# A change to a kernel

A Trainium2 kernel in raw Bass. Each change is traced through the code before it is run; then its result is given, and at the end why.

## The inputs

The reference program's inputs, by name, type and shape:

~~~text
L0_attn_h_t: float32 [8, 1024, 256]
L0_attn_W_DQ: float32 [256, 32]
L0_attn_b_DQ: float32 [32]
L0_attn_W_UQ: float32 [32, 1024]
L0_attn_b_UQ: float32 [1024]
L0_attn_W_DKV: float32 [256, 32]
L0_attn_b_DKV: float32 [32]
L0_attn_W_UK: float32 [32, 1024]
L0_attn_b_UK: float32 [1024]
L0_attn_W_UV: float32 [32, 1024]
L0_attn_b_UV: float32 [1024]
L0_attn_W_QR: float32 [32, 256]
L0_attn_b_QR: float32 [256]
L0_attn_W_KR: float32 [256, 32]
L0_attn_b_KR: float32 [32]
L0_attn_W_O: float32 [1024, 256]
L0_attn_b_O: float32 [256]
L0_ffn_g_info: float32 [12, 2, 256]
L0_ffn_W_qkv: float32 [256, 768]
L0_ffn_W_proj: float32 [256, 256]
L0_ffn_b_proj: float32 [256]
~~~

## The kernel

This version passes the check below. Parts that the changes do not touch are left out, as marked.

~~~python
import concourse.bass as bass
from concourse import mybir
from contextlib import ExitStack
F32 = mybir.dt.float32
F32R = mybir.dt.float32r
ALU = mybir.AluOpType
ACT = mybir.ActivationFunctionType
AX = mybir.AxisListType
B, S, D = 8, 1024, 256
HA, CA, DK = 8, 32, 128
HB, DB, REG = 16, 16, 5
P = 128
NC = S // P
HALF = S // 2
KD = D // P
QA_, QB_ = HA // 4, HB // 4
GA, GB = 2 * QA_, 2 * QB_
GROUPS = GA + GB
BIG = float(2.0 ** 60)
SCALE_A = float((DK + CA) ** -0.5)
SCALE_B = float(DB ** -0.5)
EPS = 1e-5
PART_K, PART_Q = (0, 0, 1), (0, 1, 0)
A_DIMS = 3 * CA
A_MAX_ROWS = A_DIMS + 2
A_ROWS = A_MAX_ROWS + 2 * HA
B_DIMS = 3 * DB
B_MAX_ROWS = B_DIMS + 2
B_ROWS = B_MAX_ROWS + 2
STEPS_A, STEPS_B = GA * NC, GB * NC
STEPS = STEPS_A + STEPS_B
PARTS = 4
STORES = ("cq", "qk0", "kt0", "kb", "qk1", "kt1", "qk2", "qk3")
RING = 4
# ... lines 35 to 41 stand in the diff
def max_units(kind, g):
    return [("m" + kind, g, a, c, kh, e) for c in range(4) for a in range(2) for kh in range(2) for e in range(2)]
def heads_of(kind, g):
    return (g // 2, g % 2) if kind == "a" else (g % QB_, g // QB_)
def pass_batch(b):
    more = b + 1 < B
    q = [("q", b, c) for c in range(NC)]
    s = [("x", b + 2)] if b + 2 < B else []
    s += [("lat", b, 0), ("lat", b, 1)] + ([("ln", b + 1)] if more else []) + (q[:2] if more else q)
    s += [("root", b + 1)] if more else [("cosroot", 6)]
    s += [("qk0", b, 0), ("qk0", b, 1), ("cq", b)]
    s += [("inv", b + 1)] if more else []
    s += [("first",)] if b == 1 else []
    s += [("cosroot", b - 2)] if b in (2, 4, 6) else []
    s += [("kt0", b, 0), ("kt0", b, 1)] + (q[2:4] if more else []) + [("kb", b, 0), ("kb", b, 1)]
    s += [("va", b), ("qk1", b, 0), ("qk1", b, 1)]
    s += [("v", b, c) for c in range(4)]
    s += [] if more else [("draw",)]
    s += [("kt1", b, 0), ("kt1", b, 1)] + (q[4:6] if more else [])
    s += [("t", b + 1, 0)] if more else []
    s += [("qk2", b, 0), ("qk2", b, 1)] + [("v", b, c) for c in range(4, NC)]
    s += [("t", b + 1, 1)] + q[6:] if more else [("mt", 0), ("mt", 1)]
    s += [("qk3", b, 0), ("qk3", b, 1)]
    lo = {2: 0, 4: 2, 6: 4, 7: 6}.get(b)
    if lo is not None:
        at = s.index(("kt0", b, 0) if more else ("qk0", b, 0))
        for part in range(COS_PARTS):
            s.insert(at + 1 + 2 * part, ("cos", lo, part))
    return s
def pass_jobs():
    extra = []
    for g in range(GA):
        units = max_units("a", g)
        extra += units[:2] + ([("fa", "a", g - 1)] if g else []) + units[2:]
    pairs = [extra[i:i + 2] for i in range(0, len(extra), 2)]
    out = [("t", 0, 0), ("t", 0, 1)]
    for b in range(B):
        jobs = pass_batch(b)
        if b >= 2:
            n = len(pairs) // (B - 2)
            mine = pairs[(b - 2) * n:(b - 1) * n] if b + 1 < B else pairs[(b - 2) * n:]
            if b + 1 == B:
                jobs.insert(len(jobs) - 4, ("fa", "a", GA - 1))
            for i in reversed(range(len(mine))):
                at = 3 + i * (len(jobs) - (4 if b + 1 < B else 10)) // len(mine)
# ... lines 87 to 153 stand in the diff
        of = 2 if len(slots) == STEPS_B and RV_AT <= k < RV_AT + NC // 2 else 3
        out += [(j, of) for part in step for j in part if j[0] != "rv" or j[1] == 0]
    return out
def index(jobs, used=(0, 0, 0, 0)):
    used, at, turn = list(used), {}, 0
    for j, of in jobs:
        bank = 2 if j[0] == "rv" else turn % of
        at[j] = bank, used[bank]
        used[bank] += 1
        turn = turn if j[0] == "rv" else bank + 1
    return at, tuple(used)
def less(a, b):
    return tuple(x - y for x, y in zip(a, b))
TAIL = [("po", c) for c in range(4, NC)]
PASS = pass_jobs()
# ... lines 169 to 174 stand in the diff
LOOP = less(U_A, R0)
R1 = tuple(x + (B - 1) * y for x, y in zip(R0, LOOP))
AT_LAST, U_LAST = index(banks(JOBS_LAST), R1)
AT_TAIL, _ = index([(j, 3) for j in TAIL], U_LAST)
class Spot:
    def __init__(self, at, b=None):
        (self.bank, self.fixed), self.b = at, b
    def before(self):
        return self.fixed if self.b is None else self.b * LOOP[self.bank] + self.fixed
    def upto(self):
        return self.fixed + 1 if self.b is None else self.b * LOOP[self.bank] + (self.fixed + 1)
def pass_spot(job):
    return Spot(AT_PASS[job])
def a_spot(n, b, job):
    return Spot(AT_A0[job]) if b is None else Spot(AT_A[job], b)
def b_spot(b, last, job):
    return Spot(AT_LAST[job]) if last else Spot(AT_B[job], b)
def dn_spot(n, i):
    if i + 1 < QUADS:
        return a_spot(n, n - 1 if n else None, ("dn", i))
    return b_spot(n, n + 1 == B, ("dn", i))
def tail_spot(job):
# ... lines 197 to 209 left out
def program(nc, ctx, io, out):
# ... lines 211 to 217 left out
        return nc.dram_tensor(name, shape, F32, kind="Internal").ap()
# ... lines 219 to 235 left out
    KA = sb("KA", [P, HA, S], F32R)
    QA = sb("QA", [P, S], F32R)
# ... lines 238 to 243 left out
    XR = sb("XR", [P, NC // 2, D])
    OA = sb("OA", [P, QA_, S])
    OB = sb("OB", [P, PACK, S])
    OS = sb("OS", [P, HALF])
# ... lines 248 to 303 left out
    n2, dots, root, newton = [take(NH) for _ in range(4)]
# ... lines 305 to 339 left out
    st_out = [sem(f"st_out{i}") for i in range(RING)]
    va_out = [sem(f"va_out{i}") for i in range(2)]
    vb_out = sem("vb_out")
# ... lines 343 to 371 left out
    sha_in = sem("sha_in")
    shb_in = sem("shb_in")
# ... lines 374 to 387 left out
    NUSE = len(STORES) // RING
    LD_C, LD_A, LD_B, LD_Z = 4 * 16, 3 * 16, 16 * 16, 6 * 16
    def wait_apart(eng, what, count):
        eng.wait_ge(what, count)
        eng.sem_inc(passed, 1)
# ... lines 393 to 397 left out
    def ring_of(b, name):
        f = STORES.index(name)
        return f % RING, 16 * (NUSE * b + f // RING)
    block = ctx.enter_context(nc.Block())
    @block.sync
    def _(sp):
# ... lines 404 to 429 left out
        for h in range(HA):
            row = A_MAX_ROWS + 8 * (h // 4) + h % 4
            for w in range(2):
                sp.dma_start(KA[row + 4 * w:row + 4 * w + 1, h, :].bitcast(F32), one_row[0:1, :]).then_inc(sel_in, 16)
# ... lines 434 to 437 left out
        def store(b, name):
# ... lines 439 to 442 left out
            sp.dma_start(dst.rearrange("t p s -> p t s"), ring[buf][0:store_rows(name)]).then_inc(st_out[buf], 16)
        def stored(b, name):
            buf, base = ring_of(b, name)
            wait_apart(sp, st_out[buf], base + 16)
        def load_c(n):
            for i, part in enumerate(PART_Q):
                sp.dma_start(QA[CA * i:CA * i + CA].bitcast(F32), cq_d[n, part]).then_inc(ld_c, 16)
        def load_kb(n):
            sp.dma_start(KA[A_DIMS:A_MAX_ROWS].bitcast(F32), kb_d[n]).then_inc(ld_c, 16)
        def load_va(n):
            sp.dma_start(VA[:, :, :], va_d[n].rearrange("p (c i) -> p c i", c=NC)).then_inc(ld_va, 16)
        def load_vb(n):
            sp.dma_start(VB[:, :, :, :].rearrange("p c h d -> p (c h d)"), vb_d[n]).then_inc(ld_vb, 16)
        def load_a(n, q):
            for i, part in enumerate(PART_K):
                sp.dma_start(KA[CA * i:CA * i + CA, 4 * q:4 * q + 4].bitcast(F32),
                             kt_d[n, q, part].rearrange("(h i) s -> i h s", i=CA)).then_inc(ld_a[q], 16)
        def load_b(n, q):
            for side, dst, parts in ((0, QB, PART_Q), (1, KB, PART_K)):
                for e in range(2):
                    for i, part in enumerate(parts):
                        src = qk_d[n, q, part, 64 * side:64 * side + 64].rearrange("(a e d) s -> e d a s", a=2, e=2)
                        rows = slice(64 * e + DB * i, 64 * e + DB * i + DB)
                        sp.dma_start(dst[rows, 2 * q:2 * q + 2].bitcast(F32), src[e]).then_inc(ld_b[q], 16)
                    src = mask_rows[1 - side, :, n, :].unsqueeze(1).to_broadcast([2, 2, S])
                    rows = slice(64 * e + B_DIMS, 64 * e + B_MAX_ROWS)
                    sp.dma_start(dst[rows, 2 * q:2 * q + 2].bitcast(F32), src).then_inc(ld_b[q], 16)
        def shift(n, kind, g, spot):
            at = n * GROUPS + (g if kind == "a" else GA + g)
            slot = g % 2
            q, hf = heads_of(kind, g)
            cols = slice(hf * HALF, (hf + 1) * HALF)
            wait_apart(sp, m_free[spot.bank], spot.upto())
            sp.dma_start(sh_d[slot].rearrange("w p i -> p w i"), sh[:, :, :]).then_inc(sh_out, 16)
            wait_apart(sp, sh_out, at * 16 + 16)
            if kind == "a":
                row = A_MAX_ROWS + 8 * q
                sp.dma_start(QA[row:row + 8, cols].bitcast(F32),
                             sh_d[slot].rearrange("w (h c) i -> (w h) (c i)", h=4)).then_inc(sha_in, 16)
            else:
                src = sh_d[slot].rearrange("w (e a c) i -> e w a (c i)", e=2, a=2)
                for e in range(2):
                    rows = slice(64 * e + B_MAX_ROWS, 64 * e + B_ROWS)
                    sp.dma_start(QB[rows, 2 * q:2 * q + 2, cols].bitcast(F32), src[e]).then_inc(shb_in, 16)
        def dens(n, kind, g):
            at = n * GROUPS + (g if kind == "a" else GA + g)
            slot = g % 2
            q, hf = heads_of(kind, g)
            cols = slice(hf * HALF, (hf + 1) * HALF)
            if kind == "a":
                for i in (2 * g, 2 * g + 1):
                    spot = dn_spot(n, i)
                    wait_apart(sp, m_free[spot.bank], spot.upto())
                sp.dma_start(den_d[slot].rearrange("w h s -> h w s"), DEN[0:P:32, :, :]).then_inc(den_out, 16)
                wait_apart(sp, den_out, at * 16 + 16)
                sp.dma_start(RC[:, slot, :, :], den_d[slot].rearrange("w h (r c) -> (h r) w c", c=16)
                             ).then_inc(rc_in, 16)
            else:
                wait_apart(sp, o_free, at + 1)
                src = OS[0:P:32, :] if q % 2 else OB[DB:P:32, q // 2, cols]
                sp.dma_start(den_d[slot, 0], src).then_inc(den_out, 16)
                wait_apart(sp, den_out, at * 16 + 16)
                sp.dma_start(RC[:, slot, 0, :], den_d[slot, 0].rearrange("h (r c) -> (h r) c", c=16)
                             ).then_inc(rc_in, 16)
        def recs(n, kind, g):
            at = n * GROUPS + (g if kind == "a" else GA + g)
            slot = g % 2
            wait_apart(sp, rc_done, at + 1)
            to = rec_d[slot] if kind == "a" else recb_d[slot, :, slot, :]
            sp.dma_start(to.rearrange("h (r c) -> h r c", c=16), RC[:, slot, 0, :]).then_inc(rec_out, 16)
            wait_apart(sp, rec_out, at * 16 + 16)
            if at >= 2:
                wait_apart(sp, o_done, at - 1)
            if kind == "a":
                src = rec_d[slot].unsqueeze(1).to_broadcast([4, 32, HALF])
            else:
                src = recb_d[slot].rearrange("h w s -> (h w) s").unsqueeze(1).to_broadcast([8, 16, HALF])
            sp.dma_start(RB[:, slot, :], src).then_inc(rb_in[slot], 16)
        def load_residual(b, f):
            wait_apart(sp, out_done, PRIMED + b * 32 + f * 16)
            sp.dma_start(XR[:, :, :], io["x"][b, f * HALF:(f + 1) * HALF, :].rearrange("(c p) d -> p c d", p=P)
                         ).then_inc(xr_in, 16)
# ... lines 525 to 529 left out
        def freed(b, q):
            wait_apart(sp, e_done, b * (2 * STEPS) + 2 * (STEPS_A + NC * (QB_ + q + 1)))
        def load_z(b):
# ... lines 533 to 535 left out
            for e in range(2):
# ... lines 537 to 540 left out
                for w in range(2):
                    to, of = lo + B_DIMS + w, lo + B_DIMS + 1 - w
                    sp.dma_start(dst[to:to + 1], src[of:of + 1]).then_inc(z_in, 16)
        def passing(j):
# ... lines 545 to 548 left out
            elif kind == "first":
                wait_apart(sp, sel_in, 2 * HA * 16)
                wait_apart(sp, zeros_in, 2 * 16)
                wait_apart(sp, ones_out, 16)
                for name in ("cq", "kt0", "kb", "kt1"):
                    stored(0, name)
                load_c(0)
                load_a(0, 0)
                load_kb(0)
                load_a(0, 1)
                wait_apart(sp, va_out[0], 16)
                load_va(0)
            elif kind == "cq":
                wait_apart(sp, cq_split, j[1] + 1)
                store(j[1], kind)
            elif kind in STORES and j[2] == 1:
                spot = pass_spot(j)
                wait_apart(sp, m_free[spot.bank], spot.upto())
                store(j[1], kind)
            elif kind == "va":
                b, spot = j[1], pass_spot(j)
                wait_apart(sp, m_free[spot.bank], spot.upto())
                sp.dma_start(va_d[b], VAs[:, b % 2, :]).then_inc(va_out[b % 2], 16)
            elif kind == "v" and j[2] == NC - 1:
                spot = pass_spot(j)
                wait_apart(sp, m_free[spot.bank], spot.upto())
                sp.dma_start(vb_d[j[1]], VB[:, :, :, :].rearrange("p c h d -> p (c h d)")).then_inc(vb_out, 16)
            elif kind == "fa":
                if j[2]:
                    wait_apart(sp, sha_in, j[2] * 16)
                shift(0, "a", j[2], pass_spot(j))
        prime(sp, out_done)
        for j in PASS:
            passing(j)
        def masks_out():
            for f in range(2):
                spot = pass_spot(("mt", f))
                wait_apart(sp, m_free[spot.bank], spot.upto())
            for s in range(2):
                sp.dma_start(mask_d[s], mask_f[:, s, :]).then_inc(mask_out, 16)
            wait_apart(sp, mask_out, 32)
            for e in range(2):
                sp.dma_start(KB[64 * e + B_MAX_ROWS:64 * e + 64, :, :].bitcast(F32),
# ... lines 592 to 665 stand in the diff
            a_steps(b + 1, b, True)
        b_steps(B - 1, True)
        dens(B - 1, "b", GB - 1)
        recs(B - 1, "b", GB - 1)
        store_out(B - 1, 1, [tail_spot(("po", c)) for c in range(4, NC)])
        wait_apart(sp, out_done, PRIMED + B * 32)
    @block.gpsimd
    def _(pool):
        nc.gpsimd.memset(ident[:, :], 0.0).then_inc(ident_in, 1)
        pool.wait_ge(ident_in, 1)
        nc.gpsimd.affine_select(out=ident[:, :], in_=ident[:, :], compare_op=ALU.not_equal, fill=1.0, base=0,
                                pattern=[[-1, P]], channel_multiplier=1).then_inc(const_ready, 1)
        fills = [(one_row[:, :], 1.0), (zero[:, :], 0.0), (KA[96:P].bitcast(F32), 0.0), (latT[96:97, :], 1.0),
                 (ones32[:, :], 1.0), (VB[:, :, :, :], 1.0), (QA[96:P, :].bitcast(F32), 1.0)]
        pool.wait_ge(const_ready, 1)
        for i, (where, value) in enumerate(fills):
            nc.gpsimd.memset(where, value).then_inc(filled, 1)
            pool.wait_ge(filled, i + 1)
        def normalise(b):
            i = b % 2
            pool.wait_ge(inv_done, b + 1)
            if b >= 2:
# ... lines 688 to 693 left out
        def split_cq(b):
# ... lines 695 to 698 left out
            if base:
                pool.wait_ge(st_out[buf], base)
# ... lines 701 to 713 left out
        def add_four(n, i, t):
# ... lines 715 to 722 left out
            wait_apart(pool, e_done, n * (2 * STEPS) + (2 * k + 2))
            nc.gpsimd.tensor_tensor(four, probs(k - 1) if t == 1 else four, probs(k), ALU.add).then_inc(summed, 1)
        def residual(b, f):
            part = XR[:, :, :]
            wait_apart(pool, xr_in, b * 32 + f * 16 + 16)
            nc.gpsimd.tensor_tensor(part, part, cst[:, :].unsqueeze(1).to_broadcast([P, 4, D]), ALU.add
                                    ).then_inc(xr_ready, 1)
        def scale(n, kind, g):
            at = n * GROUPS + (g if kind == "a" else GA + g)
# ... lines 732 to 734 left out
            wait_apart(pool, rb_in[slot], n * (GROUPS * 8) + ((g if kind == "a" else GA + g) // 2 * 16 + 16))
            wait_apart(pool, o_free, at + 1)
            if kind == "b" and q % 2:
                part, dst = OS[:, :], OB[:, q // 2, cols]
                nc.gpsimd.tensor_tensor(part, part, RB[:, slot, :], ALU.mult).then_inc(scaled, 1)
                wait_apart(pool, scaled, n * 4 + (g // 2 + 1))
                wait_apart(pool, o_done, n * GROUPS + (GA + g))
                nc.gpsimd.tensor_tensor(dst, dst, part, ALU.add).then_inc(o_done, 1)
# ... lines 743 to 745 left out
        def a_steps(n, b, before):
            for i in range(QUADS):
                add_four(n, i, 1)
                if i % 2 == 0:
                    if i >= 4:
                        scale(n, "a", i // 2 - 2)
                    elif before:
                        scale(b, "b", GB - 2 + i // 2)
                add_four(n, i, 2)
                add_four(n, i, 3)
                if not before and i == 3:
                    pool.wait_ge(st_out[3], NUSE * B * 16)
                    nc.gpsimd.memset(Z[:, :].bitcast(F32), 0.0).then_inc(z_clear, 1)
        def b_steps(b, last):
            n = b + 1
            residual(b, 0)
            for g in range(GB):
                if g < 2:
                    scale(b, "a", GA - 2 + g)
# ... lines 765 to 772 left out
        scale(B - 1, "b", GB - 2)
        scale(B - 1, "b", GB - 1)
    @block.scalar
    def _(act):
        def passing(j):
            kind = j[0]
            if kind == "t":
                _, b, f = j
# ... lines 781 to 790 left out
            elif kind == "q":
                _, b, c = j
# ... lines 793 to 800 left out
            elif kind in STORES and kind != "cq":
                _, b, hf = j
                spot, rows = pass_spot(j), store_rows(kind)
                buf, base = ring_of(b, kind)
                if hf == 0 and base:
                    act.wait_ge(st_out[buf], base)
# ... lines 807 to 809 left out
            elif kind == "v":
                _, b, c = j
# ... lines 812 to 814 left out
                elif c == 0:
                    act.wait_ge(vb_out, b * 16)
# ... lines 817 to 819 left out
            elif kind == "va":
                b, spot = j[1], pass_spot(j)
                if b >= 2:
                    act.wait_ge(va_out[b % 2], b // 2 * 16)
# ... lines 824 to 832 left out
        def exps(n, k, kind):
            step = n * STEPS + k
            if step >= 4:
                act.wait_ge(pv_done, step - 3)
                if 4 <= k < STEPS_A + 4:
                    j = k - 4
                    act.wait_ge(summed, n * (3 * QUADS) + (3 * (j // 4) + max(0, j % 4 - 1) + 1))
            for pair in range(2):
                act.wait_ge(s_full, n * (2 * STEPS) + (2 * k + pair + 1))
                nc.scalar.activation(probs(k)[:, 2 * pair:2 * pair + 2, :],
                                     Sg[pair][:, :].rearrange("p (j s) -> p j s", j=2), ACT.Exp,
                                     scale=SCALE_A if kind == "a" else SCALE_B).then_inc(e_done, 1)
        def take_out(n, kind, g):
            at = GA + g if kind == "b" else g
            q, hf = heads_of(kind, g)
            cols = slice(hf * HALF, (hf + 1) * HALF)
            act.wait_ge(pv_done, n * STEPS + NC * (at + 1))
            if kind == "a":
                nc.scalar.activation(OA[:, q, cols], O[:, :], ACT.Copy).then_inc(o_free, 1)
            elif q % 2:
                if g > 1:
                    act.wait_ge(o_done, n * GROUPS + (at - 1))
# ... lines 855 to 857 left out
        def take_dens(n, i):
            spot, at = dn_spot(n, i), n * GROUPS + i // 2
            if i % 2 == 0 and (n or i):
                last = at - 1 if i else (n - 1) * GROUPS + (GA - 1)
# ... lines 862 to 864 left out
        def a_steps(n, b, before):
            for k in range(STEPS_A):
                exps(n, k, "a")
                if k == 0 and before:
                    take_out(b, "b", GB - 1)
# ... lines 870 to 873 left out
        def b_steps(b, last):
            for k in range(STEPS_B):
                exps(b, STEPS_A + k, "b")
                if k == 0:
                    take_out(b, "a", GA - 1)
# ... lines 879 to 882 left out
                if k in (RS_AT, RS_AT + 1):
                    hf, spot = k - RS_AT, b_spot(b, last, ("rs", k - RS_AT))
# ... lines 885 to 887 left out
                if k == RT_AT - 2:
# ... lines 889 to 891 left out
                if k in (RT_AT, RT_AT + 1):
                    hf, spot = k - RT_AT, b_spot(b, last, ("rt", k - RT_AT))
# ... lines 894 to 901 left out
        take_out(B - 1, "b", GB - 1)
    @block.tensor
    def _(pe):
        mm = nc.tensor.matmul
        def passing(j):
            kind = j[0]
            if kind == "t":
                _, b, f = j
# ... lines 910 to 921 left out
            if kind in ("ma", "fa", "mt"):
                job(j, spot, 0, None)
                return
            if spot.fixed:
                pe.wait_ge(m_free[spot.bank], spot.before())
            m, b = M4[spot.bank], j[1]
            if kind in ("lat", "qk0", "qk1", "qk2", "qk3"):
# ... lines 929 to 936 left out
                for k in range(KD):
                    done = mm(m[0:rows, :], w[:, k, :], xnT[b % 2][:, k, hf * HALF:(hf + 1) * HALF],
                              start=(k == 0), stop=(k == KD - 1))
            elif kind in ("kt0", "kt1", "kb"):
# ... lines 941 to 944 left out
                done = mm(m[0:store_rows(kind), :], lhs, latT[0:97, hf * HALF:(hf + 1) * HALF], start=True, stop=True)
# ... lines 946 to 949 left out
            elif kind == "q":
                for k in range(KD):
                    done = mm(m[:, 0:D + HB], xnT[b % 2][:, k, j[2] * P:(j[2] + 1) * P], wq_x[:, k, :],
                              start=(k == 0), stop=(k == KD - 1))
            elif kind == "v":
                for k in range(KD):
                    done = mm(m[:, 0:D], xnT[b % 2][:, k, j[2] * P:(j[2] + 1) * P], Wqkv[:, k, 2 * D:3 * D],
                              start=(k == 0), stop=(k == KD - 1))
            done.then_inc(m_full[spot.bank], 1)
        def job(j, spot, n, b, last_batch=False):
# ... lines 960 to 962 left out
            elif not (spot.b is None and spot.fixed == 0):
                pe.wait_ge(m_free[spot.bank], spot.before())
            m = M4[spot.bank]
            if kind in ("ma", "mb"):
                _, g, a, c, kh, e = j
# ... lines 968 to 971 left out
                if kind == "ma":
# ... lines 973 to 975 left out
                    done = mm(m[:, :], QA[0:A_MAX_ROWS, at:at + P], KA[0:A_MAX_ROWS, 4 * q + 2 * a + e, keys],
                              start=True, stop=True)
                else:
# ... lines 979 to 981 left out
                    done = mm(m[:, :], QB[rows, 2 * q + a, at:at + P], KB[rows, 2 * q + a, keys],
                              start=True, stop=True)
            elif kind == "fa":
                pe.wait_ge(nm_ready, n * GROUPS + ((j[2] if j[1] == "a" else GA + j[2]) + 1))
# ... lines 986 to 990 left out
            elif kind == "rs":
                if j[1] == 0:
                    pe.wait_ge(z_in, n * LD_Z + LD_Z)
                for i in range(2 * QB_):
                    done = mm(m[:, :], Z[:, 144 * i - 16 * i:144 * i - 16 * i + P],
# ... lines 996 to 1002 left out
            elif kind == "rv":
                c = j[1]
                rt = b_spot(n, last_batch, ("rt", c // 4))
                pe.wait_ge(m_free[rt.bank], rt.upto())
                for q in range(QB_):
                    for jj in range(4):
                        h = 4 * q + jj
                        done = mm(m[32 * jj:32 * jj + 32, 8 * q:8 * q + 8], of_v(c, h),
                                  PRT[:, c, 8 * h:8 * h + 8], start=(c == 0 and q == 0), stop=(c == NC - 1),
                                  skip_group_check=True)
                if c + 1 < NC:
                    return
            elif kind == "dn":
                i = j[1]
                pe.wait_ge(summed, n * (3 * QUADS) + (3 * i + 3))
                for jj in range(4):
                    done = mm(m[32 * jj:32 * jj + 32, :], ones32[:, :], SUM[:, i % 2, jj, :], start=True, stop=True,
                              skip_group_check=True)
            elif kind == "po":
                if j[1] == 0:
                    pe.wait_ge(reg_fix, n + 1)
                if j[1] == NC // 2:
                    pe.wait_ge(o_done, n * GROUPS + GROUPS)
                at = j[1] * P
                for q in range(QA_):
                    mm(m[:, 0:D], OA[:, q, at:at + P], NA[:, q, :], start=(q == 0), stop=False)
# ... lines 1029 to 1035 stand in the diff
            step = k if kind == "a" else STEPS_A + k
            if c == 0 and pair == 0:
                if kind == "a":
                    pe.wait_ge(sha_in, max(GA, n * GA + (g + 1)) * 16)
                else:
# ... lines 1041 to 1047 stand in the diff
                else:
                    rows = slice(64 * e, 64 * e + B_ROWS)
                    last = mm(to, KB[rows, 2 * q + pair, ks], QB[rows, 2 * q + pair, qs], start=True, stop=True)
            last.then_inc(s_full, 1)
        def values(n, k, kind):
            g, c = k // NC, k % NC
            q, _ = heads_of(kind, g)
            step = k if kind == "a" else STEPS_A + k
            if c == 0 and not (n == 0 and step == 0):
                pe.wait_ge(o_free, n * GROUPS + step // NC)
            elif c == 0:
                pe.wait_ge(m_free[3], U_PASS[3])
            if step == 0:
                pe.wait_ge(ld_va, n * 16 + 16)
            elif step == STEPS_A:
                pe.wait_ge(ld_vb, n * 16 + 16)
            pe.wait_ge(e_done, n * (2 * STEPS) + (2 * step + 2))
            for jj in range(4):
                lhs = VA[:, c, :] if kind == "a" else of_v(c, 4 * q + jj)
                last = mm(O[32 * jj:32 * jj + 32, :], lhs, probs(step)[:, jj, :], start=(c == 0), stop=(c == NC - 1),
                          skip_group_check=True)
            last.then_inc(pv_done, 1)
        def of_batch(j, n, b):
            own = j[0] in ("mb", "dn", "rs", "rt", "rv", "po") or (j[0] == "fa" and j[1] == "b")
            return b if own else n
# ... lines 1073 to 1077 left out
        for h in range(HA):
            g = Sg[0][0:97, 64 * h:64 * h + 33]
            mm(g, Lp[:, h, :], Rp[:, h, :], start=True, stop=False)
            last = mm(g, sel[0:CA, :], KRp[0:CA, h, :], start=False, stop=True)
        last.then_inc(setup_pe, 1)
        for h in range(HA):
            j, q = h % 4, h // 4
            last = mm(M[1 + q][32 * j:32 * j + 32, 0:D], Wuv[:, h, :], Wo[:, h, :], start=True, stop=True)
        last.then_inc(setup_pe, 1)
        pe.wait_ge(setup_dve, 1)
        for h in range(HA):
            last = mm(M[0][:, 0:D], buvb[:, h, :], Wo[:, h, :], start=(h == 0), stop=(h == HA - 1))
# ... lines 1090 to 1093 left out
        def a_steps(n, b, before):
            slots = JOBS_A if before else JOBS_A0
            def some(k, part):
                for j in slots[k][part]:
                    job(j, a_spot(n, b, j), b if j[0] == "po" else n, b)
            for k in range(STEPS_A):
                some(k, 0)
                scores(n, k, "a", 0)
                some(k, 1)
                scores(n, k, "a", 1)
                some(k, 2)
                if k:
                    values(n, k - 1, "a")
                elif before:
                    values(b, STEPS_B - 1, "b")
                some(k, 3)
        def b_steps(b, last):
            n = b + 1
            slots = JOBS_LAST if last else JOBS_B
            def some(k, part):
                for j in slots[k][part]:
                    at = ("rv", 0) if j[0] == "rv" else j
# ... lines 1116 to 1124 stand in the diff
                else:
                    values(b, STEPS_A - 1, "a")
                some(k, 3)
        a_steps(0, None, False)
        for b in range(B - 1):
            b_steps(b, False)
            a_steps(b + 1, b, True)
        b_steps(B - 1, True)
        values(B - 1, STEPS_B - 1, "b")
        for j in TAIL:
            job(j, tail_spot(j), B - 1, B - 1, True)
    @block.vector
    def _(dve):
        v = nc.vector
        own = Tally(dve, chain)
        def inverse(y, x, t, ready=None):
            for link in (lambda: v.reciprocal(y, y),
                         lambda: v.tensor_tensor(t, y, y, ALU.mult),
                         lambda: v.tensor_tensor(t, t, x, ALU.mult),
                         lambda: v.tensor_scalar(t, t, -0.5, 1.5, ALU.mult, ALU.add)):
                own.link(link())
                own.settle()
            last = v.tensor_tensor(y, y, t, ALU.mult)
# ... lines 1148 to 1206 left out
        def cosines(lo, part):
# ... lines 1208 to 1210 left out
            if part == 0:
# ... lines 1212 to 1214 left out
            if part == 0:
                own.link(v.reciprocal(y[:, 0:half], y[:, 0:half]))
            elif part == 1:
                own.link(v.reciprocal(y[:, half:2 * half], y[:, half:2 * half]))
            elif part == 2:
                own.link(v.tensor_tensor(t, y, y, ALU.mult))
            elif part == 3:
                own.link(v.tensor_tensor(t, t, x, ALU.mult))
            elif part == 4:
                own.link(v.tensor_scalar(t, t, -0.5, 1.5, ALU.mult, ALU.add))
            elif part == 5:
                own.link(v.tensor_tensor(y, y, t, ALU.mult))
            elif part == 6:
# ... lines 1228 to 1259 left out
        def passing(j):
# ... lines 1261 to 1271 left out
            elif kind in ("ma", "fa", "mt"):
                job(j, pass_spot(j), 0, None)
            elif kind == "lat":
                _, b, hf = j
# ... lines 1276 to 1283 left out
            elif kind in STORES and kind != "cq":
                _, b, hf = j
# ... lines 1286 to 1292 left out
            elif kind == "q" and j[2] % 4 == 3:
                _, b, c = j
# ... lines 1295 to 1298 left out
        def job(j, spot, n, b):
# ... lines 1300 to 1304 left out
            if kind in ("ma", "mb"):
                _, g, a, c, kh, e = j
                unit = 8 * a + 4 * e + c if kind == "ma" else 8 * e + 4 * a + c
# ... lines 1308 to 1311 left out
            elif kind == "fa":
                at = j[2] if j[1] == "a" else GA + j[2]
                if not (n == 0 and at == 0):
                    dve.wait_ge(sh_out, n * (GROUPS * 16) + at * 16)
# ... lines 1316 to 1327 left out
        def invert(n, kind, g):
            at = n * GROUPS + (g if kind == "a" else GA + g)
# ... lines 1330 to 1335 left out
        def peak(b, last):
            rs = b_spot(b, last, ("rs", 1))
# ... lines 1338 to 1341 left out
        def registers(b, last, part):
            if part == 0:
                rv = b_spot(b, last, ("rv", 0))
# ... lines 1345 to 1347 left out
            elif part == 1:
                own.settle()
                own.link(v.reciprocal(rt1[:, :, :, :], rt1[:, :, :, :]))
            elif part == 2:
# ... lines 1352 to 1358 left out
        def fix(b):
            wait_apart(dve, or_ready, b + 1)
            wait_apart(dve, o_done, b * GROUPS + (GA + QB_))
# ... lines 1362 to 1365 left out
        def a_steps(n, b, before):
            slots = JOBS_A if before else JOBS_A0
            for k in range(STEPS_A):
                for j in (j for part in slots[k] for j in part):
                    job(j, a_spot(n, b, j), b if j[0] == "po" else n, b)
                if k == 5 and before:
                    invert(b, "b", GB - 1)
                if k >= 15 and k % NC == 7:
                    invert(n, "a", k // NC - 1)
        def b_steps(b, last):
            n = b + 1
            slots = JOBS_LAST if last else JOBS_B
            for k in range(STEPS_B):
                if k == 44:
                    fix(b)
                for j in (j for part in slots[k] for j in part):
                    own_batch = j[0] in ("mb", "dn", "rs", "rt", "rv", "po") or (j[0] == "fa" and j[1] == "b")
                    job(j, b_spot(b, last, ("rv", 0) if j[0] == "rv" else j), b if own_batch else n, b)
                if k == RS_AT + 3:
                    peak(b, last)
                if 0 <= k - RX_AT < 4:
                    registers(b, last, k - RX_AT)
                if k == 7:
                    invert(b, "a", GA - 1)
# ... lines 1390 to 1392 left out
        n0, per = own.n, GROUPS + 1 + 5 + GA
        for b in range(B - 1):
# ... lines 1395 to 1397 left out
            assert own.n == per, (own.n, per)
        own.base, own.n = (B - 1) * per + n0, 0
        b_steps(B - 1, True)
        invert(B - 1, "b", GB - 1)
# ... lines 1402 to 1408 left out
    at = {k[len("L0_attn_"):]: v for k, v in a.items() if k.startswith("L0_attn_")}
# ... lines 1410 to 1450 left out
~~~

## The check

Each version is built for the chip and then run in the instruction-level simulator with its race detector on. The run must end, and the outputs must be finite and agree with the reference within bounds. A version can fail by a data race, a semaphore race, a deadlock, NaN or inf, wrong values, a read of memory that it has not written, or a refusal by the build. The simulator fills memory that was never written with NaN and refuses most reads of bytes that still belong to an earlier tile. The race detector takes semaphore waits and drains, with what follows from them, as order. Queue order serves between TensorE's matmuls and transposes, except in the row-tile case below; on another engine it does not order a compute instruction's write after an earlier compute instruction's read, whatever the distance. It also counts as data races, when nothing orders them, two engines on one PSUM bank and 32-partition quadrant, reads included; two matmuls from different row tiles of one tiling mode into one bank and quadrant; and two Pool instructions in which different Q7 cores both read or both write the same 16 partitions, the cores being counted from each operand's start partition. A wait on an engine's compute instruction covers its earlier compute instructions. Most reads of SBUF or PSUM bytes last written under another tensor's name are refused, padding included.

## Change 1, to the kernel above

~~~diff
--- before.py
+++ after.py
@@ -35,7 +35,8 @@
 COS_PARTS = 8
 SILENT = ("x", "t", "ln", "root", "inv", "cq", "first", "cosroot", "cos", "draw")
 PRIMED = 1
-RS_AT, RT_AT, RV_AT, RX_AT = 3, 9, 12, 17
+RS_AT, RT_AT, RV_AT, RX_AT = 5, 11, 14, 19
+PO_B, PO_A = (45, 47, 53, 55), (13, 14, 15, 16)
 QUADS = STEPS_A // 4
 PACK = QB_ // 2
 ROOT_OPS = 5
@@ -87,67 +88,71 @@
                 jobs[at:at] = mine[i]
         out += jobs
     return out
-def place(s, at, kind, nxt):
-    units = max_units(kind, nxt)
-    for i in range(NC):
-        step, (u0, u1, u2, u3) = s[at + i], units[4 * i:4 * i + 4]
-        if len(s) == STEPS_B and at + i < 2:
-            step[1] += [u0]
-            step[2] = [u1] + step[2]
-            step[3] += [u2, u3]
-        elif len(s) == STEPS_B and kind == "a":
-            step[0] += [u0, u1]
-            step[2] = [u2, u3] + step[2]
-        elif len(s) == STEPS_B:
-            step[0] += [u0, u1]
-            step[1] += [u2]
-            step[2] = [u3] + step[2]
-        elif kind == "a":
-            step[1] += [u0]
-            step[2] = [u1] + step[2] + [u2]
-            step[3] += [u3]
-        else:
-            step[2] += [u0, u1]
-            step[3] += [u2, u3]
+def unit_slots():
+    few = {RS_AT, RS_AT + 1, RT_AT, RT_AT + 1, *range(RV_AT, RV_AT + NC // 2), *PO_B}
+    counts_a = [4 if k in PO_A else 5 for k in range(STEPS_A)]
+    rest = (GROUPS * 4 * NC - sum(counts_a) - 3 * len(few), STEPS_B - len(few))
+    counts_b, i = [], 0
+    for k in range(STEPS_B):
+        counts_b.append(3 if k in few else (i + 1) * rest[0] // rest[1] - i * rest[0] // rest[1])
+        i += k not in few
+    order = [("a", 2), ("a", 3)] + [("b", g) for g in range(GB)] + [("a", 0), ("a", 1)]
+    stream = [u for kind, g in order for u in max_units(kind, g)]
+    units, ends, at = [], [[] for _ in range(STEPS)], 0
+    for k, n in enumerate(counts_a + counts_b):
+        units.append(stream[at:at + n])
+        for i in range(at, at + n):
+            if i % (4 * NC) == 4 * NC - 1:
+                kind, g = order[i // (4 * NC)]
+                ends[(k + 1) % STEPS].append(("fa", kind, g))
+        at += n
+    assert at == len(stream)
+    return units, ends
+UNITS, FA = unit_slots()
+def lay(step, units, fa, sizes, behind):
+    i, n = sizes[0], sizes[0] + sizes[1]
+    step[0] += units[:i]
+    step[1] += units[i:n]
+    step[2] = fa + (units[n:] + step[2] if behind else step[2] + units[n:])
 def jobs_b(more):
     s = [[[] for _ in range(PARTS)] for _ in range(STEPS_B)]
-    for g in range(GB):
-        if g + 1 < GB:
-            s[g * NC + 1][2].append(("fa", "b", g + 1))
-        elif more:
-            s[g * NC + 1][2].append(("fa", "a", 0))
     s[3][3].append(("dn", QUADS - 1))
     for hf in range(2):
         s[RS_AT + hf][2].append(("rs", hf))
         s[RT_AT + hf][2].append(("rt", hf))
     for c in range(NC):
         s[RV_AT + c // 2][2].append(("rv", c))
-    for c, at in enumerate((45, 47, 53, 55)):
+    for c, at in enumerate(PO_B):
         s[at][2].append(("po", c))
-    for g in range(GB):
-        if g + 2 < GB:
-            place(s, g * NC, "b", g + 2)
-        elif more:
-            place(s, g * NC, "a", g + 2 - GB)
+    for k in range(STEPS_B):
+        units = [u for u in UNITS[STEPS_A + k] if more or u[0] == "mb"]
+        fa = [j for j in FA[STEPS_A + k] if more or j[1] == "b"]
+        registers = RV_AT <= k < RV_AT + NC // 2
+        sizes = (2, 0) if registers or (units and units[0][0] == "ma") else (2, 1)
+        lay(s[k], units, fa, sizes, registers)
     return s
 def jobs_a(first):
     s = [[[] for _ in range(PARTS)] for _ in range(STEPS_A)]
-    for g in range(GA):
-        if g + 1 == GA:
-            s[g * NC + 1][2].append(("fa", "b", 0))
-        elif not first:
-            s[g * NC + 1][2].append(("fa", "a", g + 1))
     for i in range(QUADS - 1):
         s[4 * i + 7][3].append(("dn", i))
     if not first:
-        for c, at in enumerate((13, 14, 15, 16)):
+        for c, at in enumerate(PO_A):
             s[at][2].append(("po", 4 + c))
-    for g in range(GA):
-        if g + 2 >= GA:
-            place(s, g * NC, "b", g + 2 - GA)
-        elif not first:
-            place(s, g * NC, "a", g + 2)
+    for k in range(STEPS_A):
+        units = [u for u in UNITS[k] if not first or u[0] == "mb"]
+        fa = [j for j in FA[k] if not first or j[1] == "b"]
+        sizes = (2, 1) if units and units[0][0] == "ma" else (2, 0) if k in PO_A else (3, 0)
+        lay(s[k], units, fa, sizes, False)
     return s
+def halves_order(slots):
+    out = []
+    for step in slots:
+        pair, last = [], 1
+        for part in step[0:2]:
+            last = part[-1][5] if part and part[-1][0] == "mb" else last
+            pair.append((1 - last, last))
+        out.append(pair)
+    return out
 def banks(slots):
     out = []
     for k, step in enumerate(slots):
@@ -169,6 +174,7 @@
 AT_PASS, U_PASS = index([(j, 4) for j in PASS if j[0] not in SILENT])
 JOBS_A0, JOBS_A = jobs_a(True), jobs_a(False)
 JOBS_B, JOBS_LAST = jobs_b(True), jobs_b(False)
+ORDER_B, ORDER_LAST = halves_order(JOBS_B), halves_order(JOBS_LAST)
 AT_A0, R0 = index(banks(JOBS_A0), U_PASS)
 AT_B, U_B = index(banks(JOBS_B), R0)
 AT_A, U_A = index(banks(JOBS_A), U_B)
@@ -592,74 +598,80 @@
                              ones_d.unsqueeze(1).to_broadcast([64 - B_MAX_ROWS, 2 * QB_, S])).then_inc(ones_in, 16)
             wait_apart(sp, ones_in, 32)
         def a_steps(n, b, before):
-            for g in range(GA):
-                if not before and g == 0:
-                    for i in range(2):
-                        wait_apart(sp, va_out[i], B // 2 * 16)
-                    masks_out()
-                    load_b(0, 0)
-                    wait_apart(sp, vb_out, B * 16)
-                    load_vb(0)
-                kind, nxt = ("a", g + 1) if g + 1 < GA else ("b", 0)
-                if before or kind == "b":
-                    shift(n, kind, nxt, a_spot(n, b, ("fa", kind, nxt)))
-                if g:
-                    dens(n, "a", g - 1)
-                elif before:
-                    dens(b, "b", GB - 1)
-                if before:
-                    if g == 0:
+            for k in range(STEPS_A):
+                for _, kind, g in FA[k]:
+                    if before or kind == "b":
+                        shift(n, kind, g, a_spot(n, b, ("fa", kind, g)))
+                if not before:
+                    if k == 0:
+                        for i in range(2):
+                            wait_apart(sp, va_out[i], B // 2 * 16)
+                        masks_out()
+                        load_b(0, 0)
+                        wait_apart(sp, vb_out, B * 16)
+                        load_vb(0)
+                    if k == 8:
+                        load_b(0, 1)
+                        for i in range(RING):
+                            wait_apart(sp, st_out[i], NUSE * B * 16)
+                    if k == 16:
+                        load_b(0, 2)
+                    if k == 24:
+                        load_b(0, 3)
+                else:
+                    if k == 1:
+                        dens(b, "b", GB - 1)
+                    if k == 5:
+                        recs(b, "b", GB - 1)
+                    if k == 7:
                         freed(b, 3)
                         load_b(n, 3)
+                    if k == 16:
                         wait_apart(sp, pv_done, b * STEPS + STEPS)
                         load_vb(n)
-                    if g == 2:
+                    if k == 18:
                         store_out(b, 1, [a_spot(n, b, ("po", c)) for c in range(4, NC)])
-                if g == 3:
+                if k == 25:
                     load_z(n)
-                if g:
-                    recs(n, "a", g - 1)
-                elif before:
-                    recs(b, "b", GB - 1)
-                if not before and g == 1:
-                    load_b(0, 1)
-                if not before and g == 2:
-                    for i in range(RING):
-                        wait_apart(sp, st_out[i], NUSE * B * 16)
-                    load_b(0, 2)
-                    load_b(0, 3)
+                if k >= NC and k % NC == 4:
+                    dens(n, "a", k // NC - 1)
+                if k >= NC and k % NC == 7:
+                    recs(n, "a", k // NC - 1)
         def b_steps(b, last):
             n = b + 1
-            for g in range(GB):
-                if g + 1 < GB:
-                    shift(b, "b", g + 1, b_spot(b, last, ("fa", "b", g + 1)))
-                elif not last:
-                    shift(n, "a", 0, b_spot(b, last, ("fa", "a", 0)))
-                if g:
-                    dens(b, "b", g - 1)
-                else:
+            for k in range(STEPS_B):
+                for _, kind, g in FA[STEPS_A + k]:
+                    if kind == "b":
+                        shift(b, "b", g, b_spot(b, last, ("fa", "b", g)))
+                    elif not last:
+                        shift(n, "a", g, b_spot(b, last, ("fa", "a", g)))
+                if k >= NC and k % NC == 1:
+                    dens(b, "b", k // NC - 1)
+                if k == 2:
+                    load_residual(b, 0)
+                if k == 4:
                     dens(b, "a", GA - 1)
-                if g == 0:
-                    load_residual(b, 0)
+                if k == 7:
+                    recs(b, "a", GA - 1)
                 if not last:
-                    if g == 1:
+                    if k == 10:
                         wait_apart(sp, pv_done, b * STEPS + STEPS_A)
                         load_c(n)
-                        load_a(n, 0)
                         load_kb(n)
                         load_va(n)
-                    if g == 2:
+                    if k == 16:
+                        load_a(n, 0)
+                    if k == 24:
                         load_a(n, 1)
-                    if g > 4:
-                        freed(b, g - 5)
-                        load_b(n, g - 5)
-                if g == 7:
+                    if k > 5 * NC and k % NC == 2:
+                        freed(b, k // NC - 5)
+                        load_b(n, k // NC - 5)
+                if k == 57:
                     store_out(b, 0, [b_spot(b, last, ("po", c)) for c in range(4)])
+                if k == 59:
                     load_residual(b, 1)
-                if g:
-                    recs(b, "b", g - 1)
-                else:
-                    recs(b, "a", GA - 1)
+                if k >= NC and k % NC == 5:
+                    recs(b, "b", k // NC - 1)
         a_steps(0, None, False)
         for b in range(B - 1):
             b_steps(b, False)
@@ -1029,7 +1041,7 @@
                 for q in range(PACK):
                     done = mm(m[:, 0:D], OB[:, q, at:at + P], Wp[:, q, :], start=False, stop=(q == PACK - 1))
             done.then_inc(m_full[spot.bank], 1)
-        def scores(n, k, kind, pair):
+        def scores(n, k, kind, pair, order=(0, 1)):
             g, c = k // NC, k % NC
             q, hf = heads_of(kind, g)
             qs, ks = slice(hf * HALF, (hf + 1) * HALF), slice(c * P, (c + 1) * P)
@@ -1041,7 +1053,7 @@
                     pe.wait_ge(shb_in, n * (GB * 32) + (g + 1) * 32)
             if not (n == 0 and step == 0):
                 pe.wait_ge(e_done, n * (2 * STEPS) + (2 * step + pair - 1))
-            for e in ((0, 1) if kind == "a" or pair == 0 else (1, 0)):
+            for e in order:
                 to = Sg[pair][:, e * HALF:(e + 1) * HALF]
                 if kind == "a":
                     last = mm(to, KA[0:A_ROWS, 4 * q + 2 * pair + e, ks], QA[0:A_ROWS, qs], start=True, stop=True)
@@ -1116,9 +1128,9 @@
                     job(j, b_spot(b, last, at), of_batch(j, n, b), b, last)
             for k in range(STEPS_B):
                 some(k, 0)
-                scores(b, k, "b", 0)
+                scores(b, k, "b", 0, (ORDER_LAST if last else ORDER_B)[k][0])
                 some(k, 1)
-                scores(b, k, "b", 1)
+                scores(b, k, "b", 1, (ORDER_LAST if last else ORDER_B)[k][1])
                 some(k, 2)
                 if k:
                     values(b, k - 1, "b")
~~~

### Trace

1. Hunks in order.
 - Constants: RS_AT, RT_AT, RV_AT and RX_AT move by 2; PO_B and PO_A are named.
 - `place` becomes `unit_slots` and `lay`, giving UNITS and FA. This moves the maximum units and the `fa` jobs, so M bank turns and m_full/m_free counts change. `halves_order` is added.
 - ORDER_B and ORDER_LAST are added.
 - SP `a_steps` and `b_steps` run per step: shifts (sh_d, QA/QB rows, sh_out, sha_in, shb_in), dens, recs, loads, stores.
 - `scores` takes `order`; PE `b_steps` passes it. The Sg halves are the same, their order differs.

2. Sizes: QA_=2, QB_=4, GA=4, GB=8, GROUPS=12, NC=8, STEPS_A=32, STEPS_B=64. Each group has 32 units, so the total is 384. counts_a is 28*5+4*4 = 156. `few` is {5,6,11,12,14,15,16,17,45,47,53,55}, 12 entries, so 36 units. rest = (192, 52), whose telescoped sum is exactly 192. The assert `at == len(stream)` holds: 156+36+192 = 384.

3. Positions of `fa`, from `ends[(k + 1) % STEPS]`.
 - a2: index 31 lies in step 6 (30..34), so fa is at A step 7.
 - a3: steps 0..12 hold 65 units and index 63 lies in step 12, so fa is at step 13.
 - b0: 65+16 = 81 after step 16; index 95 lies in step 19 (91..95), so fa is at step 20.
 - b1: step 26 holds 126..130, index 127, so fa is at step 27.
 - a1: last unit at step 95, so fa is at A step 0.
 The old places were a1 at 1, a2 at 9, a3 at 17, b0 at 25, b1 at B step 1.

4. Are all units ready in the first A phase? b1 units start at step 20 and b2 units at step 26. SP issues `load_b(0, 1)` at k=8 and `load_b(0, 2)` at k=16, before the shifts at 20 and 27, so SP does not need PE to pass a point that waits on a later load. Group b3 starts at index 160, beyond 156, so in B, and its load is issued at k=24. No cycle appears there. PE's own ld_b waits are among the omitted lines.

5. Does the index of M uses agree between engines? PE, DVE and SP use the same AT tables, built from `banks(JOBS_*)`. FA entries are filtered alike in `jobs_a`, `jobs_b` and SP: `before or kind == "b"` against `not first or j[1] == "b"`, and for the last batch `kind == "b"` or `not last`. No KeyError and no missing job arises.

6. `halves_order`: for `mb`, element 5 is e. It gives (1-last, last), both halves exactly once. `s_full` still follows the second matmul, and both halves lie in Sg[pair], so nothing is lost. Row tiles differ by e, but each half is 512 fp32, one bank, so the two halves use separate banks. This closes.

7. Sequence on shb_in. SP executes for n=0, `shift(0,"b",0)` at k=20: after `wait_apart(sp, m_free[...], spot.upto())` and the sh_out wait, two QB DMAs, each `.then_inc(shb_in, 16)`, giving 32. At k=27 `shift(0,"b",1)` issues two more, giving 64. PE's wait for b0 is `pe.wait_ge(shb_in, n * (GB * 32) + (g + 1) * 32)`, value 32, met at `c == 0 and pair == 0` of B step 0, which is step 32.

8. Question: can b1's increments help to meet the wait for 32? What stands between b0's QB DMAs and b1's is k=24's `load_b(0, 3)`, k=25's `load_z`, dens/recs for the a groups, m_free of fa b1, and sh_out. None of the printed lines waits on shb_in. The sh_out wait covers the sh_d write of b1; it is no wait for b0's count on shb_in. PE's fa b1 at step 27 precedes PE's wait at step 32. The Trainium skill's page on DMA states that completion is not FIFO per issuing engine, and that two DMAs in flight on one semaphore can satisfy a wait before the first has fully landed. So 32 can be reached from parts of b0 and b1. Nothing orders b1's increments after the wait or after b0's increments.

9. Did the old placement have that? fa b(g+1) came at step g*8+1 part 2, after PE had passed the wait for b g at step g*8 and within its queue order; m_free of that fa then carried the order to SP. For the pass, the code has `if j[2]: wait_apart(sp, sha_in, j[2] * 16)` before each shift, and no PE wait on `sha_in` lies between those shifts. The new A/B phases have neither. The same pattern hits sha_in from n=1: a1 is shifted at A step 0 and a2 at step 7, while PE's wait for a1, `(n*4+2)*16`, is at step 8. The suspicion stands.

10. Data side of the QA shifts. a2 (q=1, hf=0) writes QA rows 106..113, columns 0:512. Group 0 scores read `QA[0:A_ROWS, qs]`, rows 0..113, columns 0:512, at steps 0..7. fa a2 sits in step 7 part 2, behind both score calls of step 7 on PE. The m_free wait covers fa's matmul and so the earlier matmuls; ordered.
 a3 (q=1, hf=1) writes rows 106..113, columns 512:1024. Group 1 reads those at steps 8..15. fa a3 is at step 13, so steps 14 and 15 are after it on PE. SP's shift waits only for fa a3's m_free and sh_out. PE's sha_in wait for group 1 was at step 8. So from n=1 the QA write is unordered with the score reads at 14 and 15. The multiplying KA rows are other heads' zeros, so values would barely show it, but the access is a data race. n=0 is exempt, since a shifts are skipped there.

11. Remaining places. SP's `store_out(b, 1)` at k=18 follows PO_A 13..16. `load_c(n)` at k=10 waits pv_done for STEPS_A, behind all A scores of batch b, and `load_a(n, 0)` follows it at k=16; fine. `freed` at k=42, 50, 58 waits for b groups 4, 5, 6 complete, before each load; fine. The maximum buffers of DVE are in omitted lines, as is whether they take neighbouring groups by parity; the group order alternates parity throughout (3→0, 7→0).

12. Weighing. The shb_in overlap occurs already in batch 0, on every schedule as an absent order: b1's increments are issued without b0's wait having passed. The QA data race needs batch 1's A phase, step 13, well after. No earlier cycle or build refusal was found. The forecast is a semaphore race on shb_in, with the data race on QA behind it; the remaining doubt is whether the detector reports the shared semaphore ahead of the QA overlap.

Verdict before the run: it fails with a semaphore race (chance of passing: 6 in 100).

### Result

The version failed with a semaphore race.

~~~text
SemaphoreRace: PE (I-12441) waits for semaphore $162 shb_in >= 32, which can be met by SP (I-509) (incremented it to 16), SP (I-510) (incremented it to 32) and also by SP (I-562) (incremented it to 48), SP (I-563) (incremented it to 64): on hardware the wait may pass after either.
~~~

## Trying a fix

Steps 8 and 9 found it: I-509 and I-510 are b0's two QB DMAs, I-562 and I-563 are b1's, counting to 48 and 64 beside PE's wait for 32. Each shift must wait for its predecessor's count. Step 10's QA overlap needs an e_done wait.

~~~diff
--- before.py
+++ after.py
@@ -483,8 +483,14 @@
             wait_apart(sp, sh_out, at * 16 + 16)
             if kind == "a":
+                if n:
+                    wait_apart(sp, sha_in, (n * GA + g) * 16)
+                    if g >= 2:
+                        wait_apart(sp, e_done, n * (2 * STEPS) + 2 * NC * (g - 1))
                 row = A_MAX_ROWS + 8 * q
                 sp.dma_start(QA[row:row + 8, cols].bitcast(F32),
                              sh_d[slot].rearrange("w (h c) i -> (w h) (c i)", h=4)).then_inc(sha_in, 16)
             else:
+                if n or g:
+                    wait_apart(sp, shb_in, (n * GB + g) * 32)
                 src = sh_d[slot].rearrange("w (e a c) i -> e w a (c i)", e=2, a=2)
                 for e in range(2):
~~~

Every shb_in or sha_in increment now follows those of the group before, so no later group can stand in for it. For a3 the e_done wait asks for step 15, which needs summed only to quad 2 and SP work issued earlier; PE wants a3 at step 24. A cycle therefore looks unlikely. The remaining doubt is the unprinted DVE and ACT lines around the moved units and register steps, where a second fault may hide. Chance of passing: 72 in 100.

The patched version passed the check.

The pass bears out that chaining `shb_in` cures the reported fault. No message named `sha_in`; its chain rests on the printed lines. The patched version was not run on a chip. The `e_done` wait was not tested alone. For a3 it closes the QA overlap; for a2 `m_free` behind step 7 already ordered the write after the reads. "Each shift must wait for its predecessor's count" is too wide: before a0, a1 and a later batch's b0, PE's own wait for the group before already gives that order.

## Why change 1 failed

The Trainium skill's page on DMA decides the case: completions are not FIFO, so two DMAs in flight on one semaphore can fill each other's count. Before the change, the `m_free` wait for fa b1, placed behind PE's wait for b0, kept them apart. An increment ordered after those already counted is safe, which the new waits supply.

The trace in hindsight. The forecast was right, by the true cause. Steps 7 and 8 decided it, and the recounts in steps 2 and 3 (384 units, 156 in A) hold.

Step 9 is too wide in "The new A/B phases have neither". `fa` a1 at A step 0 stands in part 2, behind PE's wait for a0 at that step, so a0 and a1 are still ordered. Pairs such as b0 with b1 and a1 with a2 are not.

Step 10's QA overlap (rows 106..113, columns 512:1024, steps 14 and 15) follows from the printed lines, but no run reported it. The patched version orders a3's write behind the exponentials of step 15, and so behind those reads. The result settles step 12's doubt over which is reported first. Step 11 left DVE's maximum buffers open on omitted lines; the pass gives no sign of a fault there.

To carry over. When a schedule moves a DMA earlier than the consumer's wait for the previous DMA on the same semaphore, check that something else orders its increments after the previous full count, such as a wait on the issuing engine, since the consumer's wait no longer separates them.
